# A change to a kernel

A Trainium2 kernel in raw Bass. Each change is traced through the code before it is run; then its result is given, and at the end why.

## The inputs

From the reference program:

~~~python
kernel_name = 'mk_adj_preln_d1_adj_256_747664'
_drawn_inputs = setup_inputs
def setup_inputs(seed: int = 0):
    np.random.seed(seed)
    _w = jnp.asarray
    def _rec_inputs():
        import jax
        import jax.numpy as jnp
        _gk = jax.random.key(seed)
        x = -0.0005207 + 1.001 * jax.random.normal(jax.random.fold_in(_gk, 1), (8192, 256), jnp.float32)
        _a = jax.random.bernoulli(jax.random.fold_in(_gk, 2), 0.00195312, (8192, 8192))
        _a = jnp.logical_or(_a, jnp.swapaxes(_a, -1, -2))
        _a = jnp.logical_or(_a, jnp.eye(8192, dtype=bool))
        adj = _a.astype(jnp.int32)
        return x, adj
    x, adj = _rec_inputs()
    def _L0_gnn_setup():
        import jax, jax.numpy as jnp
        import numpy as np
        N, D, H = (8192, 256, 128)
        NEG_BIG = -1000000000.0
        LEAKY_SLOPE = 0.01
        key = jax.random.key(seed)
        ks = jax.random.split(key, 6)
        inlayer = jax.random.normal(ks[0], (N, D), jnp.float32)
        inlayer2 = jax.random.normal(ks[1], (N, D), jnp.float32)
        adj_mat = jax.random.randint(ks[2], (N, N), 0, 2, jnp.int32)
        W = jax.random.uniform(ks[3], (H, D), jnp.float32, -1.0, 1.0) * np.float32(np.sqrt(6.0 / (D + H)))
        b = jnp.zeros((H,), jnp.float32)
        w1 = jax.random.uniform(ks[4], (H,), jnp.float32, -1.0, 1.0) * np.float32(np.sqrt(6.0 / (H + 1)))
        b1 = jnp.zeros((1,), jnp.float32)
        w2 = jax.random.uniform(ks[5], (H,), jnp.float32, -1.0, 1.0) * np.float32(np.sqrt(6.0 / (H + 1)))
        b2 = jnp.zeros((1,), jnp.float32)
        return {'inlayer': inlayer, 'inlayer2': inlayer2, 'adj_mat': adj_mat, 'W': W, 'b': b, 'w1': w1, 'b1': b1, 'w2': w2, 'b2': b2}
    _L0_gnn_all = _L0_gnn_setup()
    _L0_gnn_in = {k: v for k, v in _L0_gnn_all.items() if k in ('inlayer2', 'W', 'b', 'w1', 'b1', 'w2', 'b2', )}
    del _L0_gnn_all
    return {
        "x": x,
        "adj": adj,
        "L0_gnn_inlayer2": _L0_gnn_in["inlayer2"],
        "L0_gnn_W": _L0_gnn_in["W"],
        "L0_gnn_b": _L0_gnn_in["b"],
        "L0_gnn_w1": _L0_gnn_in["w1"],
        "L0_gnn_b1": _L0_gnn_in["b1"],
        "L0_gnn_w2": _L0_gnn_in["w2"],
        "L0_gnn_b2": _L0_gnn_in["b2"],
    }
def setup_inputs(seed=0):
    import zlib
    import numpy as np
    out = dict(_drawn_inputs(seed))
    spreads = {'L0_gnn_b': (0.0, 0.657)}
    factors = {}
    for name, (base, spread) in spreads.items():
        noise = np.random.default_rng([zlib.crc32(name.encode()), seed]).standard_normal(out[name].shape)
        drawn = base * np.exp(spread * noise) if base else spread * noise
        out[name] = jnp.asarray(drawn.astype(out[name].dtype))
    for name, factor in factors.items():
        out[name] = (out[name] * factor).astype(out[name].dtype)
    return out
~~~

## The kernel

This version passes the check below. Parts that the changes do not touch are left out, as marked.

~~~python
from contextlib import ExitStack
import concourse.bass as bass
from concourse import mybir
ALU = mybir.AluOpType
ACT = mybir.ActivationFunctionType
AX = mybir.AxisListType
F32 = mybir.dt.float32
F16 = mybir.dt.float16
BF16 = mybir.dt.bfloat16
I32 = mybir.dt.int32
P = 128
B = 32
Q = P // B
SLOPE = 0.01
EPS = 1e-5
H_SCALE = 2.0 ** 11
W_SCALE = 2.0 ** 15
M_SCALE = 2.0 ** 17
def graph_attention(nc, x, adj, inlayer2, W, b, w1, b1, w2, b2, out):
    N, D = x.shape
    HID = W.shape[0]
    ROWS = N // P
    CHUNK = 4096
    NCH = N // CHUNK
    CQ = CHUNK // Q
    MC = CQ // B
    TS = 8
    NS = ROWS // TS
    SC = MC // TS
    SQ = TS * B
    DV = D + 1
    DVP = D + 32
# ... lines 33 to 36 left out
    AS = 2
# ... lines 38 to 43 left out
    with ExitStack() as ctx:
        def sb(name, shape, dt):
            return ctx.enter_context(nc.sbuf_tensor(name, shape, dt))
        def sem(name):
            return ctx.enter_context(nc.semaphore(name))
        H = sb("H", [P, ROWS, 2, DVP], F16)
        b_word = sb("b_word", [P, NCH * CQ], F32)
# ... lines 51 to 54 left out
        wgt = sb("wgt", [P, NCH, Q, CQ], F32)
        wT = sb("wT", [P, 4, TS, P], F32)
# ... lines 57 to 66 left out
        same = sb("same", [P, B], F32)
        w12 = sb("w12", [P, 2], F32)
        b_col = sb("b_col", [P, 1], F32)
        b12 = sb("b12", [1, 2], F32)
# ... lines 71 to 78 stand in the diff
        low = sb("low", [P, ROWS], F32)
        var_eps = sb("var_eps", [P, ROWS], F32)
        neg_mul = sb("neg_mul", [P, ROWS], F32)
        D_neg = sb("D_neg", [P, ROWS], F32)
        x_sum = sb("x_sum", [P, AS * TS], F32)
        neg_mean = sb("neg_mean", [P, AS * TS], F32)
        square_sum = sb("square_sum", [P, AS * TS], F32)
        minus_half = sb("minus_half", [P, TS], F32)
        rstd = sb("rstd", [P, ROWS], F32)
        D_big = sb("D_big", [P, ROWS], F32)
        D_inv = sb("D_inv", [P, ROWS], F32)
        D_parts = sb("D_parts", [P, ROWS, 2], F16)
# ... lines 91 to 97 stand in the diff
        row0_mask = [[rp[:, 0, :], rp[:, 1, :], acc_room, rp[:, 0, :]], [rp[:, 1, :], rp[:, 0, :], rp[:, 1, :], rp[:, 0, :]]]
        small = ctx.enter_context(nc.psum_tensor("small", [P, 2, 512], F32))
        t_ps = small[:, 0, :]
        hm_ps = small[:, 0, 0:D]
        cst_ps = small[:, 0, 0:2]
# ... lines 103 to 109 stand in the diff
            return words.bitcast(F16).rearrange("p (n e) -> p n e", e=2)[:, :, 0]
        wT_words = wT[:, :, :, :].rearrange("p a t i -> p (a t i)")
        w_hi = upper_half(wT_words).rearrange("p (a t i) -> p a t i", a=4, t=TS)
        w_lo = lower_half(wT_words).rearrange("p (a t i) -> p a t i", a=4, t=TS)
# ... lines 114 to 123 left out
        def in2_stage(k):
            slot = wgt[:, k // 2, :, :].rearrange("p g n -> p (g n)") if k < 4 else \
                adj_sb[:, (k - 4) // 2, :].bitcast(F32)
            return slot[:, (k % 2) * TS * D:(k % 2 + 1) * TS * D].rearrange("p (t d) -> p t d", d=D)
        def x_stage(k):
            strip_room = H[:, TS * k:TS * (k + 1), :, :].rearrange("p t a d -> p (t a d)").bitcast(F32)
            return strip_room[:, RAW:RAW + TS * D].rearrange("p (t d) -> p t d", d=D)
# ... lines 131 to 134 left out
        V = h_f32[:, 1, :, :].rearrange("p t d -> p (t d)").rearrange(
# ... lines 136 to 138 left out
        f_cols = wgt[:, 1, 0:2, :].rearrange("p g n -> p (g n)")
        b_f32 = wgt[:, 1, 2:4, :].rearrange("p g n -> p (g n)")
        w_loaded = sem("w_loaded")
        biases_loaded = sem("biases_loaded")
# ... lines 143 to 148 stand in the diff
        b_rep_ready = sem("b_rep_ready")
        pick_ready = sem("pick_ready")
# ... lines 151 to 153 left out
        u_ready = sem("u_ready")
# ... lines 155 to 165 left out
        b_ps_ready = sem("b_ps_ready")
        b_ready = sem("b_ready")
# ... lines 168 to 178 stand in the diff
        neg_mean_ready = sem("neg_mean_ready")
        square_var_ready = sem("square_var_ready")
        var_ready = sem("var_ready")
# ... lines 182 to 184 left out
        hi_ready = sem("hi_ready")
        lo_ready = sem("lo_ready")
        hi_act_ready = sem("hi_act_ready")
        lo_dve_ready = sem("lo_dve_ready")
        D_column_ready = sem("D_column_ready")
        h_sum_done = sem("h_sum_done")
        h_sum_ready = sem("h_sum_ready")
        h_mean_ps_ready = sem("h_mean_ps_ready")
        adj_loaded = [sem(f"adj_loaded{c}") for c in range(NCH)]
        m_ready = sem("m_ready")
        p_ready = sem("p_ready")
        t_ready = sem("t_ready")
        mm_done = sem("mm_done")
        x_loaded = [sem(f"x_loaded{i}") for i in range(2)]
        fin_step = sem("fin_step")
        scaled = sem("scaled")
# ... lines 201 to 204 left out
        def row_tiles(eng, body, ahead=0):
            body(0, 0, 0)
            for v in range(ahead):
                body(2 * v + 1, 1, v)
                body(2 * v + 2, 0, v + 1)
            with eng.Fori(ahead, ROWS // 2 - 1) as v:
                body(2 * v + 1, 1, v)
                body(2 * v + 2, 0, v + 1)
# ... lines 213 to 218 stand in the diff
                eng.dma_start(stage[B * q:B * (q + 1), :, :], source[k // SC, k % SC, q]).then_inc(signal, 16)
        def load_adj(eng, I, c, quadrants=(0, 2, 1, 3)):
            for q in quadrants:
                eng.dma_start(adj_sb[B * q:B * (q + 1), c, :].rearrange("r (g n) -> r g n", g=Q),
                              adj_q[I, c, q]).then_inc(adj_loaded[c], 16)
        def load_in2(eng, first, end, quadrants):
            for k in range(first, end):
                load_strip(eng, in2_stage(k), in2_q, k, in2_loaded[k], quadrants)
        def load_x(eng, first, end, quadrants):
            for k in range(first, end):
                load_strip(eng, x_stage(k), x_q, k, xs_loaded[k], quadrants)
# ... lines 230 to 239 stand in the diff
        @block.sync
        def _(sp):
            sp.dma_start(W_sb[:, :], W).then_inc(w_loaded, 16)
# ... lines 243 to 248 stand in the diff
            for i in range(2):
                sp.dma_start(x_res[:, i, :], x_rows[i]).then_inc(x_loaded[i], 16)
# ... lines 251 to 257 stand in the diff
                        sp.dma_start(out_rows[I - 2], o_sb[:, par, :]).then_inc(o_stored[par], 16)
                        sp.dma_start(x_res[:, par, :], x_rows[I]).then_inc(x_loaded[par], 16)
            row_tiles(sp, body, ahead=1)
            for i in range(2):
                sp.wait_ge(o_ready, ROWS - 1 + i)
                sp.dma_start(out_rows[ROWS - 2 + i], o_sb[:, i, :]).then_inc(o_stored[i], 16)
            for i in range(2):
                sp.wait_ge(o_stored[i], 16 * ROWS // 2)
        @block.gpsimd
        def _(pool):
            nc.gpsimd.memset(ident[:, :], 0.0).then_inc(zeroed, 1)
            nc.gpsimd.memset(minus_half[:, :], -0.5).then_inc(zeroed, 1)
# ... lines 270 to 280 stand in the diff
                else:
                    pool.wait_ge(var_ready, k - AS + 1)
                nc.gpsimd.tensor_tensor(rstd[:, at], var_eps[:, at], minus_half[:, :], ALU.pow).then_inc(rstd_ready, 1)
            def scale_D():
                pool.wait_ge(D_exp, 1)
# ... lines 286 to 289 left out
            def affine(k):
                at = slice(TS * k, TS * (k + 1))
                pool.wait_ge(rstd_ready, rstd_order.index(k) + 1)
                nc.gpsimd.tensor_tensor(h_mul[:, at], rstd[:, at], D_big[:, at], ALU.mult).then_inc(h_mul_ready, 1)
                if k < AS:
                    pool.wait_ge(neg_mean_ready, k + 1)
                    pool.wait_ge(h_mul_ready, k + 1)
                    nc.gpsimd.tensor_tensor(h_add[:, at], neg_mean[:, at], h_mul[:, at],
                                            ALU.mult).then_inc(h_affine_ready, 1)
                else:
# ... lines 300 to 307 stand in the diff
                nc.gpsimd.tensor_copy(H[:, TS * k:TS * (k + 1), :, D],
# ... lines 309 to 315 stand in the diff
                pool.wait_ge(o_stored[par], 16 * half)
                pool.wait_ge(scaled, I + 1)
                pool.wait_ge(x_loaded[par], 16 * half + 16)
                nc.gpsimd.tensor_tensor(x_res[:, par, :], o_raw[:, par, :], x_res[:, par, :],
                                        ALU.add).then_inc(pool_step, 1)
                nc.gpsimd.tensor_scalar(o_sb[:, par, :], h_mean[:, :], no_nb[:, par:par + 1], None,
                                        ALU.mult).then_inc(pool_step, 1)
# ... lines 323 to 343 stand in the diff
        def _(act):
            act.dma_start(b_col[:, :], b.rearrange("(h o) -> h o", o=1)).then_inc(biases_loaded, 16)
            act.dma_start(b12[:, 0:1], b1.rearrange("(h o) -> h o", o=1)).then_inc(biases_loaded, 16)
            act.dma_start(b12[:, 1:2], b2.rearrange("(h o) -> h o", o=1)).then_inc(biases_loaded, 16)
            first_loads(act, (2, 3))
            def f_to_sbuf(c):
# ... lines 350 to 365 stand in the diff
                                     scale=M_SCALE).then_inc(m_ready, 1)
            def scale_rows(I, par, half):
                act.wait_ge(fin_step, 3 * I + 3)
                if not is_row(I, 0):
                    act.wait_ge(o_ready, I - 1)
                nc.scalar.activation(o_raw[:, par, :], acc[:, par, 0:D], ACT.Copy,
                                     scale=r_den[:, par:par + 1]).then_inc(scaled, 1)
            def values(n):
                act.wait_ge(h_affine_ready, n // 2 + 1)
                if n == HR - 1:
# ... lines 376 to 382 stand in the diff
                    nc.scalar.activation(h_slot(n)[:, t, :], x_stage(n // 2)[:, j % TS, :], ACT.Relu,
                                         scale=h_mul[:, j:j + 1], bias=h_add[:, j:j + 1]).then_inc(h_ready, 1)
            def high_of_values(n):
                act.wait_ge(h_ready, HALF * (n + 1))
                nc.scalar.copy(H[:, HALF * n:HALF * (n + 1), 0, 0:D], h_slot(n)).then_inc(hi_act_ready, 1)
            def x_pass(n, k, func, accum, **kw):
                if n >= HALF:
                    act.wait_ge(x_passes, n - HALF + 1)
                t = n % TS
                nc.scalar.activation(o_room[:, n % HALF, :], x_stage(k)[:, t, :], func,
                                     accum_out=accum[:, TS * k + t:TS * k + t + 1], **kw).then_inc(x_passes, 1)
# ... lines 394 to 472 stand in the diff
                scale_rows(ROWS - 2 + i, i, ROWS // 2 - 1)
        @block.vector
        def _(dve):
            steps = [0]
            def then_wait(ins):
                steps[0] += 1
                ins.then_inc(dve_step, 1)
                dve.wait_ge(dve_step, steps[0])
# ... lines 481 to 500 left out
            for a in range(Q):
                nc.vector.tensor_scalar(V[:, :, B * a:B * (a + 1)].rearrange("p m (o v) -> p m o v", o=2),
# ... lines 503 to 508 stand in the diff
            turn_in2(1)
# ... lines 510 to 518 left out
            def chunk_f(c):
                at = slice(c * ROWS // NCH, (c + 1) * ROWS // NCH)
                dve.wait_ge(f_rows_ready, c + 1)
                dve.wait_ge(in2T_ready, 2 * SC)
                then_wait(nc.vector.transpose(f_cols[:, c * CQ:(c + 1) * CQ], f_rows[:, c * CQ:(c + 1) * CQ]))
                then_wait(nc.vector.tensor_copy(f_col[:, at, :], f_cols[:, c * CQ:(c + 1) * CQ].rearrange(
                    "p (j o v) -> p j o v", o=2, v=B // 2)[:, :, :, 0]))
# ... lines 526 to 575 stand in the diff
                then_wait(nc.vector.tensor_scalar(upper_half(words), upper_half(values), W_SCALE, None, ALU.mult))
# ... lines 577 to 599 stand in the diff
                                        ALU.is_equal).then_inc(fin_step, 1)
            def finish_1(I, par, half):
                dve.wait_ge(fin_step, 3 * I + 1)
                nc.vector.tensor_tensor(den[:, par:par + 1], acc[:, par, D:DV], no_nb[:, par:par + 1],
                                        ALU.add).then_inc(fin_step, 1)
# ... lines 605 to 667 stand in the diff
                def next_weights(g, c):
                    if c == 0:
                        weights(I, g, 1)
                    elif not is_row(I, ROWS - 1):
                        weights(I + 1, g, 0)
                for u in range(NS):
                    c, g = divmod(u, Q)
                    if g == 0:
# ... lines 676 to 680 left out
                        if u == 4:
                            finish_previous(finish_2)
                    else:
                        next_weights(g, c)
# ... lines 685 to 695 stand in the diff
            for step in (finish_0, finish_1, finish_2):
                step(ROWS - 1, 1, ROWS // 2 - 1)
        @block.tensor
        def _(pe):
            pe.wait_ge(w_loaded, 3 * 16)
            pe.wait_ge(w_rep_ready, 1)
            for m in range(FM):
                mm = pe.matmul(U_ps[:, 2 * m:2 * (m + 1)], W_rep[:, m, :, :], w12[:, :],
# ... lines 704 to 709 left out
            def f_of_strip(k):
                pe.wait_ge(in2T_ready, 2 * (k + 1))
                for m in range(FM):
                    mm = pe.matmul(rp[:, k // SC, SQ * (k % SC):SQ * (k % SC + 1)], V[:, m, :], in2T[:, k % 2, m, :],
                                   start=(m == 0), stop=(m == FM - 1))
                mm.then_inc(f_done, 1)
            def b_exponents(c):
                pe.wait_ge(f_rows_ready, c + 1)
                for n in range(2):
                    mm = pe.matmul(rp[:, c, n * 512:(n + 1) * 512], f2_of[:, :],
                                   f_rows[:, c * CQ + n * 512:c * CQ + (n + 1) * 512], start=True, stop=True)
                mm.then_inc(b_ps_ready, 1)
            pe.wait_ge(u_ready, Q)
# ... lines 723 to 772 stand in the diff
    import numpy as np
    import concourse.bacc as bacc
# ... lines 775 to 785 left out
~~~

## The check

Each version is built for the chip and then run in the instruction-level simulator with its race detector on. The run must end, and the outputs must be finite and agree with the reference within bounds. A version can fail by a data race, a semaphore race, a deadlock, NaN or inf, wrong values, a read of memory that it has not written, or a refusal by the build. The simulator fills memory that was never written with NaN and refuses most reads of bytes that still belong to an earlier tile.

## Change 1, to the kernel above

~~~diff
--- before.py
+++ after.py
@@ -71,8 +71,7 @@
         ones = sb("ones", [P, P], F32)
         cst = sb("cst", [P, 2], F32)
         f_col = sb("f_col", [P, ROWS, 2], F32)
-        stats = sb("stats", [P, ROWS, 6], F32)
-        mv = sb("mv", [P, ROWS, 2], F32)
+        stats = sb("stats", [P, ROWS, 3], F32)
         tiny = sb("tiny", [P, 8], F32)
         f2_rel = sb("f2_rel", [P, ROWS], F32)
         t_row = sb("t_row", [P, ROWS], F32)
@@ -91,7 +90,7 @@
         D_inv_parts = sb("D_inv_parts", [P, ROWS, 2], F16)
         h_mul = sb("h_mul", [P, ROWS], F32)
         h_add = sb("h_add", [P, ROWS], F32)
-        h_sum = sb("h_sum", [2, D], F32)
+        h_sum = sb("h_sum", [P, D], F32)
         rp = ctx.enter_context(nc.psum_tensor("rp", [P, 2, CQ], F32))
         acc = ctx.enter_context(nc.psum_tensor("acc", [P, 2, 512], F32))
         acc_room = acc[:, :, :].rearrange("p a n -> p (a n)")
@@ -103,7 +102,7 @@
         U_ps = small[:, 1, 0:2 * FM]
         fm_ps = small[0:1, 1, 256:256 + P]
         F_ps = small[:, 1, 384:385]
-        hs_ps = small[0:2, 1, 0:D]
+        hs_ps = small[:, 1, 0:D]
         def upper_half(words):
             return words.bitcast(BF16).rearrange("p (n e) -> p n e", e=2)[:, :, 1]
         def lower_half(words):
@@ -143,6 +142,7 @@
         in2_loaded = [sem(f"in2_loaded{i}") for i in range(NS)]
         xs_loaded = [sem(f"xs_loaded{i}") for i in range(NS)]
         zeroed = sem("zeroed")
+        hs_zeroed = sem("hs_zeroed")
         ident_ready = sem("ident_ready")
         quads_ready = sem("quads_ready")
         ones_ready = sem("ones_ready")
@@ -168,11 +168,11 @@
         low_ready = sem("low_ready")
         t_ps_ready = sem("t_ps_ready")
         c_exp = sem("c_exp")
-        packed = sem("packed")
         D_exp = sem("D_exp")
         D_scaled = sem("D_scaled")
         h_mul_ready = sem("h_mul_ready")
         neg_mul_ready = sem("neg_mul_ready")
+        D_high_ready = sem("D_high_ready")
         D_parts_ready = sem("D_parts_ready")
         stats_ready = sem("stats_ready")
         x_passes = sem("x_passes")
@@ -213,6 +213,25 @@
             body(ROWS - 1, 1, ROWS // 2 - 1)
         def is_row(I, n):
             return type(I) is int and I == n
+        two_rows = ((0, 0, 0), (0, 1, 0), (0, 2, 0), (0, 3, 0), (0, 0, 1), (0, 1, 1), (1, 0, 0), (1, 1, 0),
+                    (1, 2, 0), (1, 3, 0), (0, 2, 1), (0, 3, 1), (1, 0, 1), (1, 1, 1), (1, 2, 1), (1, 3, 1))
+        strip_order = ((0, 0), (0, 1), (0, 2), (0, 3), (1, 0), (1, 1), (1, 2), (0, 4),
+                       (1, 3), (0, 5), (1, 4), (1, 5), (0, 6), (0, 7), (1, 6), (1, 7))
+        def first_two(I):
+            return is_row(I, 0) or is_row(I, 1)
+        def nth_part(I, g, c):
+            return two_rows.index((I, g, c)) + 1 if first_two(I) else 8 * I + (Q * c + g + 1)
+        def nth_strip(I, k):
+            return strip_order.index((I, k)) + 1 if first_two(I) else 8 * I + (k + 1)
+        def wgt_slot(I, c):
+            return I if first_two(I) else c
+        def wT_slot(I, k):
+            return (nth_strip(I, k) - 1) % 4 if first_two(I) else k % 4
+        def wait_high(eng, n):
+            if n % 4 == 0:
+                eng.wait_ge(hi_ready, n // 4 + 1)
+            else:
+                eng.wait_ge(hi_act_ready, n - n // 4)
         block = ctx.enter_context(nc.Block())
         def load_strip(eng, stage, source, k, signal, quadrants):
             for q in quadrants:
@@ -230,10 +249,7 @@
         def first_loads(eng, quadrants):
             load_in2(eng, 0, 4, quadrants)
             load_x(eng, 0, 1, quadrants)
-            load_in2(eng, 4, 6, quadrants)
-            load_x(eng, 1, 2, quadrants)
-            load_in2(eng, 6, 8, quadrants)
-            load_x(eng, 2, 4, quadrants)
+            load_in2(eng, 4, 8, quadrants)
         def first_adj(eng, c, quadrants):
             eng.wait_ge(in2T_ready, 2 * (6 + 2 * c))
             load_adj(eng, 0, c, quadrants)
@@ -243,6 +259,7 @@
             sp.dma_start(w12[:, 0:1], w1.rearrange("(h o) -> h o", o=1)).then_inc(w_loaded, 16)
             sp.dma_start(w12[:, 1:2], w2.rearrange("(h o) -> h o", o=1)).then_inc(w_loaded, 16)
             first_loads(sp, (0, 1))
+            load_x(sp, 1, 4, (0, 1))
             first_adj(sp, 0, (0, 1))
             load_x(sp, 4, 8, (0, 1))
             first_adj(sp, 1, (0, 1))
@@ -251,7 +268,7 @@
             def body(I, par, half):
                 for n in range(NS):
                     if n % Q == Q - 1 and not is_row(I, ROWS - 1):
-                        sp.wait_ge(m_ready, 8 * I + (n + 1))
+                        sp.wait_ge(m_ready, nth_part(I, Q - 1, n // Q))
                         load_adj(sp, I + 1, n // Q)
                     if n == NS - 1 and not (is_row(I, 0) or is_row(I, 1)):
                         sp.wait_ge(o_ready, I - 1)
@@ -270,11 +287,11 @@
             pool.wait_ge(zeroed, 2)
             nc.gpsimd.affine_select(out=ident[:, :], in_=ident[:, :], compare_op=ALU.not_equal, fill=1.0, base=0,
                                     pattern=[[-1, P]], channel_multiplier=1).then_inc(ident_ready, 1)
-            rstd_order = (0, 2, 3, 1, 4, 5, 6, 7)
+            rstd_order = (0, 2, 1, 3, 4, 5, 6, 7)
             def rstds(k):
                 at = slice(TS * k, TS * (k + 1))
                 if k < AS:
-                    pool.wait_ge(x_passes, TS * (AS + k + 1))
+                    pool.wait_ge(x_passes, 2 * TS * (k + 1))
                     nc.gpsimd.tensor_scalar(var_eps[:, at], square_sum[:, at], 1.0 / D, EPS, ALU.mult,
                                             ALU.add).then_inc(square_var_ready, 1)
                     pool.wait_ge(square_var_ready, k + 1)
@@ -300,8 +317,18 @@
                     nc.gpsimd.tensor_tensor(neg_mul[:, at], rstd[:, at], D_neg[:, at], ALU.mult).then_inc(neg_mul_ready, 1)
                     pool.wait_ge(neg_mul_ready, k - AS + 1)
                     pool.wait_ge(h_mul_ready, k + 1)
-                    nc.gpsimd.tensor_tensor(h_add[:, at], mv[:, at, 0], neg_mul[:, at],
+                    nc.gpsimd.tensor_tensor(h_add[:, at], stats[:, at, 1], neg_mul[:, at],
                                             ALU.mult).then_inc(h_affine_ready, 1)
+            def parts_of_D():
+                pool.wait_ge(D_exp, 2)
+                nc.gpsimd.tensor_copy(D_parts[:, :, 0], D_big[:, :]).then_inc(D_high_ready, 1)
+                nc.gpsimd.tensor_copy(D_inv_parts[:, :, 0], D_inv[:, :]).then_inc(D_high_ready, 1)
+                pool.wait_ge(D_high_ready, 1)
+                nc.gpsimd.tensor_tensor(D_parts[:, :, 1], D_big[:, :], D_parts[:, :, 0],
+                                        ALU.subtract).then_inc(D_parts_ready, 1)
+                pool.wait_ge(D_high_ready, 2)
+                nc.gpsimd.tensor_tensor(D_inv_parts[:, :, 1], D_inv[:, :], D_inv_parts[:, :, 0],
+                                        ALU.subtract).then_inc(D_parts_ready, 1)
             def D_column(k):
                 pool.wait_ge(h_ready, TS * (k + 1))
                 pool.wait_ge(D_parts_ready, 1)
@@ -309,7 +336,7 @@
                                       D_parts[:, TS * k:TS * (k + 1), :]).then_inc(D_column_ready, 1)
             def low_of_values(n):
                 pool.wait_ge(h_ready, HALF * (n + 1))
-                pool.wait_ge(hi_ready, n // 2 + 1)
+                wait_high(pool, n)
                 nc.gpsimd.tensor_tensor(H[:, HALF * n:HALF * (n + 1), 1, 0:D], h_slot(n),
                                         H[:, HALF * n:HALF * (n + 1), 0, 0:D], ALU.subtract).then_inc(lo_ready, 1)
             def finish(I, par, half):
@@ -323,21 +350,40 @@
                 pool.wait_ge(pool_step, 2 * I + 2)
                 nc.gpsimd.tensor_tensor(o_sb[:, par, :], o_sb[:, par, :], x_res[:, par, :],
                                         ALU.add).then_inc(o_ready, 1)
-            for k in (0, 2, 3, 1):
-                rstds(k)
+            rstds(0)
+            rstds(2)
+            rstds(1)
             scale_D()
-            for k in range(4):
-                affine(k)
+            affine(0)
+            affine(1)
+            parts_of_D()
             low_of_values(0)
+            D_column(0)
+            rstds(3)
+            affine(2)
             rstds(4)
+            D_column(1)
+            affine(3)
+            low_of_values(2)
             affine(4)
-            D_column(0)
-            for k in range(1, NS):
-                low_of_values(2 * k)
-                if k + 4 < NS:
-                    rstds(k + 4)
-                    affine(k + 4)
-                D_column(k)
+            rstds(5)
+            D_column(2)
+            low_of_values(4)
+            affine(5)
+            low_of_values(6)
+            D_column(3)
+            rstds(6)
+            rstds(7)
+            D_column(4)
+            low_of_values(8)
+            affine(6)
+            D_column(5)
+            low_of_values(10)
+            affine(7)
+            D_column(6)
+            low_of_values(12)
+            D_column(7)
+            low_of_values(14)
             pool.wait_ge(h_mean_done, 1)
             row_tiles(pool, finish, ahead=1)
         @block.scalar
@@ -350,16 +396,21 @@
                 act.wait_ge(f_done, SC * (c + 1))
                 nc.scalar.copy(f_rows[:, c * CQ:(c + 1) * CQ], rp[:, c, :]).then_inc(f_rows_ready, 1)
             def b_of_chunk(c):
-                act.wait_ge(b_ps_ready, c + 1)
+                act.wait_ge(b_ps_ready, 2 - c)
                 nc.scalar.activation(b_f32[:, c * CQ:(c + 1) * CQ], rp[:, c, :], ACT.Exp, scale=1.0 - SLOPE,
                                      bias=tiny[:, 3:4]).then_inc(b_ready, 1)
             def mask_part(I, g, c):
-                if not is_row(I, 0):
-                    act.wait_ge(p_ready, 8 * I + (Q * c + g - 7))
-                if is_row(I, 0) and c == 0 and g < 2:
-                    act.wait_ge(b_ready, g + 1)
-                if is_row(I, 0) and Q * c + g >= 3:
-                    act.wait_ge(p_ready, (1, 2, 4, 5, 6)[Q * c + g - 3])
+                n = Q * c + g
+                if is_row(I, 0) and n < 2:
+                    act.wait_ge(b_ready, 2 - g)
+                if is_row(I, 0) and n >= 3:
+                    act.wait_ge(p_ready, nth_part(0, *((0, 0), (1, 0), (3, 0), (0, 1), (1, 1))[n - 3]))
+                if is_row(I, 1):
+                    act.wait_ge(p_ready, 1)
+                if is_row(I, 2):
+                    act.wait_ge(p_ready, nth_part(1, g, c))
+                if not (first_two(I) or is_row(I, 2)):
+                    act.wait_ge(p_ready, 8 * I + (n - 7))
                 act.wait_ge(adj_loaded[c], 16 * Q * (I + 1))
                 place = row0_mask[c][g] if is_row(I, 0) else mask[:, c, g * CQ:(g + 1) * CQ]
                 nc.scalar.activation(place, adj_sb[:, c, g * CQ:(g + 1) * CQ], ACT.Relu,
@@ -376,7 +427,7 @@
                     act.wait_ge(x_passes, 2 * TS * AS)
                 if n >= HR:
                     m = n - HR
-                    act.wait_ge(hi_act_ready if m % 2 else hi_ready, m // 2 + 1)
+                    wait_high(act, m)
                     act.wait_ge(lo_dve_ready if m % 2 else lo_ready, m // 2 + 1)
                 for t in range(HALF):
                     j = HALF * n + t
@@ -394,79 +445,96 @@
             def sums(k):
                 act.wait_ge(xs_loaded[k], 64)
                 for t in range(TS):
-                    x_pass(TS * k + t, k, ACT.Copy, x_sum)
-                act.wait_ge(x_passes, TS * (k + 1))
+                    x_pass(2 * TS * k + t, k, ACT.Copy, x_sum)
+                act.wait_ge(x_passes, 2 * TS * k + TS)
                 nc.scalar.mul(neg_mean[:, TS * k:TS * (k + 1)], x_sum[:, TS * k:TS * (k + 1)],
                               -1.0 / D).then_inc(neg_mean_ready, 1)
             def squares(k):
                 act.wait_ge(neg_mean_ready, k + 1)
                 for t in range(TS):
-                    x_pass(TS * (AS + k) + t, k, ACT.Square, square_sum, bias=neg_mean[:, TS * k + t:TS * k + t + 1])
+                    x_pass(2 * TS * k + TS + t, k, ACT.Square, square_sum, bias=neg_mean[:, TS * k + t:TS * k + t + 1])
             sums(0)
-            sums(1)
+            load_x(act, 1, 2, (2, 3))
+            squares(0)
+            load_x(act, 2, 3, (2, 3))
+            load_x(act, 3, 4, (2, 3))
             f_to_sbuf(0)
             first_adj(act, 0, (2, 3))
             load_x(act, 4, 5, (2, 3))
-            squares(0)
+            sums(1)
             f_to_sbuf(1)
+            squares(1)
             load_x(act, 5, 6, (2, 3))
-            squares(1)
-            load_x(act, 6, 8, (2, 3))
             act.wait_ge(f2_rel_ready, 1)
             nc.scalar.activation(D_big[:, :], f2_rel[:, :], ACT.Exp, scale=SLOPE).then_inc(D_exp, 1)
             nc.scalar.activation(D_inv[:, :], f2_rel[:, :], ACT.Exp, scale=-SLOPE).then_inc(D_exp, 1)
             act.wait_ge(f_offset_ready, 1)
+            b_of_chunk(1)
             b_of_chunk(0)
-            b_of_chunk(1)
-            first_adj(act, 1, (2, 3))
+            values(0)
             act.wait_ge(t_ps_ready, 1)
             nc.scalar.activation(c_f32[:, :].rearrange("p (c q m) -> p q c m", c=NCH, q=Q),
                                  t_ps[:, 0:Q * ROWS].rearrange("p (q c m) -> p q c m", q=Q, c=NCH),
                                  ACT.Exp).then_inc(c_exp, 1)
-            values(0)
             mask_part(0, 0, 0)
+            mask_part(0, 1, 0)
+            load_x(act, 6, 7, (2, 3))
+            mask_part(0, 2, 0)
             values(1)
-            mask_part(0, 1, 0)
+            mask_part(0, 3, 0)
+            values(2)
+            values(3)
+            load_x(act, 7, 8, (2, 3))
             high_of_values(1)
-            mask_part(0, 2, 0)
-            values(2)
-            mask_part(0, 3, 0)
+            high_of_values(2)
+            first_adj(act, 1, (2, 3))
+            values(4)
+            values(5)
+            high_of_values(3)
+            high_of_values(5)
+            values(6)
             mask_part(0, 0, 1)
-            values(3)
-            values(4)
-            high_of_values(3)
             mask_part(0, 1, 1)
-            values(5)
-            values(6)
-            high_of_values(5)
+            high_of_values(6)
             values(7)
+            mask_part(1, 0, 0)
+            high_of_values(7)
+            mask_part(1, 1, 0)
+            mask_part(1, 2, 0)
+            mask_part(1, 3, 0)
+            mask_part(0, 2, 1)
+            mask_part(0, 3, 1)
             values(8)
-            high_of_values(7)
             values(9)
-            mask_part(0, 2, 1)
+            values(10)
             high_of_values(9)
-            mask_part(0, 3, 1)
-            values(10)
             values(11)
+            high_of_values(10)
+            mask_part(1, 0, 1)
+            high_of_values(11)
+            mask_part(1, 1, 1)
+            mask_part(1, 2, 1)
             values(12)
-            high_of_values(11)
+            mask_part(1, 3, 1)
             values(13)
-            mask_part(1, 0, 0)
             high_of_values(13)
             values(14)
             values(15)
-            mask_part(1, 1, 0)
+            high_of_values(14)
+            mask_part(2, 0, 0)
             high_of_values(15)
-            mask_part(1, 2, 0)
-            mask_part(1, 3, 0)
-            act.wait_ge(packed, 1)
-            for g in range(Q):
-                mask_part(1, g, 1)
+            mask_part(2, 1, 0)
+            mask_part(2, 2, 0)
+            mask_part(2, 3, 0)
+            scale_rows(0, 0, 0)
             def body(I, par, half):
-                if not (is_row(I, 0) or is_row(I, 1)):
-                    for c in range(NCH):
-                        for g in range(Q):
+                if first_two(I):
+                    return
+                for c in range(NCH):
+                    for g in range(Q):
+                        if not (is_row(I, 2) and c == 0):
                             mask_part(I, g, c)
+                if not is_row(I, 2):
                     scale_rows(I - 2, par, half - 1)
             row_tiles(act, body, ahead=1)
             for i in range(2):
@@ -503,6 +571,8 @@
                                         U_ps.rearrange("p (m o) -> p m o", m=FM).unsqueeze(3)
                                         .broadcast_to([P, FM, 2, B // 2]),
                                         quads[:, B * a:B * a + 1], None, ALU.mult).then_inc(u_ready, 1)
+            dve.wait_ge(u_ready, Q)
+            nc.vector.memset(hs_ps, 0.0).then_inc(hs_zeroed, 1)
             dve.wait_ge(cst_ps_ready, 1)
             nc.vector.tensor_copy(cst[:, :], cst_ps).then_inc(u_ready, 1)
             dve.wait_ge(ident_ready, 1)
@@ -526,50 +596,48 @@
                 then_wait(nc.vector.reduce_max(tiny[:, 6 + c:7 + c], f_col[:, at, 1], AX.X))
                 if c == 1:
                     nc.vector.tensor_tensor(tiny[:, 0:1], tiny[:, 6:7], tiny[:, 7:8], ALU.max).then_inc(f_max_part, 1)
+            pair_stats = stats[:, :, :].rearrange("p (j e) s -> p j (e s)", e=2)
             def raw_stats(first, end):
-                for j in range(first, end):
+                for j in range(first, end, 2):
                     if j == first or j % TS == 0:
                         dve.wait_ge(xs_loaded[j // TS], 64)
-                    nc.vector.bn_stats(out=stats[:, j, :], in_=x_stage(j // TS)[:, j % TS, :]).then_inc(stats_ready, 1)
-            def mean_var(k):
+                    nc.vector.bn_stats(out=pair_stats[:, j // 2, :],
+                                       in_=x_stage(j // TS)[:, j % TS:j % TS + 2, :].rearrange("p t d -> p d t")
+                                       ).then_inc(stats_ready, 1)
+            def variance(k):
                 at = slice(TS * k, TS * (k + 1))
-                dve.wait_ge(stats_ready, TS * (k - AS + 1))
-                for j in range(TS * k, TS * (k + 1)):
-                    ins = nc.vector.bn_aggr(out=mv[:, j, :], in_=stats[:, j, :])
-                then_wait(ins)
-                nc.vector.tensor_scalar(var_eps[:, at], mv[:, at, 1], EPS, None, ALU.add).then_inc(var_ready, 1)
+                dve.wait_ge(stats_ready, TS // 2 * (k - AS + 1))
+                nc.vector.tensor_scalar(var_eps[:, at], stats[:, at, 2], 1.0 / D, EPS, ALU.mult,
+                                        ALU.add).then_inc(var_ready, 1)
             for k in range(2, NS):
                 turn_in2(k)
-            raw_stats(16, 28)
-            mean_var(2)
             chunk_f(0)
-            raw_stats(28, 31)
+            raw_stats(16, 20)
+            raw_stats(20, 24)
             chunk_f(1)
-            raw_stats(31, 32)
-            mean_var(3)
+            variance(2)
             dve.wait_ge(u_ready, Q + 1)
             then_wait(nc.vector.tensor_tensor(tiny[:, 4:5], cst[:, 0:1], cst[:, 1:2], ALU.add))
             dve.wait_ge(fm_ps_ready, 1)
             nc.vector.reduce_max(tiny[0:1, 1:2], fm_ps, AX.X).then_inc(f_max_ready, 1)
-            raw_stats(32, 34)
+            raw_stats(24, 28)
             dve.wait_ge(F_ps_ready, 1)
             then_wait(nc.vector.tensor_copy(tiny[:, 2:3], F_ps))
             nc.vector.tensor_scalar(f2_rel[:, :], f_col[:, :, 1], tiny[:, 2:3], None,
                                     ALU.subtract).then_inc(f2_rel_ready, 1)
             nc.vector.tensor_scalar(tiny[:, 3:4], F_ps, SLOPE - 1.0, None, ALU.mult).then_inc(f_offset_ready, 1)
+            raw_stats(28, 32)
             then_wait(nc.vector.tensor_tensor(tiny[:, 5:6], tiny[:, 4:5], tiny[:, 2:3], ALU.add))
             then_wait(nc.vector.tensor_scalar(t_row[:, :], f_col[:, :, 0], tiny[:, 5:6], 1.0 - SLOPE, ALU.add, ALU.mult))
             nc.vector.tensor_scalar(low[:, :], t_row[:, :], -1.0, 0.0, ALU.mult, ALU.min).then_inc(low_ready, 1)
-            raw_stats(34, 40)
-            mean_var(4)
-            raw_stats(40, 44)
+            variance(3)
             def high_of_values(n):
                 dve.wait_ge(h_ready, HALF * (n + 1))
                 nc.vector.tensor_copy(H[:, HALF * n:HALF * (n + 1), 0, 0:D], h_slot(n)).then_inc(hi_ready, 1)
             def low_of_values(n):
                 at = slice(HALF * n, HALF * (n + 1))
                 dve.wait_ge(h_ready, HALF * (n + 1))
-                dve.wait_ge(hi_act_ready, n // 2 + 1)
+                wait_high(dve, n)
                 nc.vector.tensor_tensor(H[:, at, 1, 0:D], h_slot(n), H[:, at, 0, 0:D],
                                         ALU.subtract).then_inc(lo_dve_ready, 1)
             def pack(words, values):
@@ -577,23 +645,27 @@
                 return nc.vector.scalar_tensor_tensor(out=lower_half(words), in0=values, scalar=W_SCALE,
                                                       in1=upper_half(words), op0=ALU.mult, op1=ALU.subtract)
             def pack_b(c):
-                dve.wait_ge(b_ready, c + 1)
+                dve.wait_ge(b_ready, 2 - c)
                 return pack(b_word[:, c * CQ:(c + 1) * CQ], b_f32[:, c * CQ:(c + 1) * CQ])
             def weights(I, g, c):
-                dve.wait_ge(m_ready, 8 * I + (Q * c + g + 1))
+                dve.wait_ge(m_ready, nth_part(I, g, c))
+                if first_two(I) and c == 1 and g == 0:
+                    dve.wait_ge(t_ready, nth_strip(I, 3))
+                if is_row(I, 2) and c == 0 and g == 0:
+                    dve.wait_ge(t_ready, nth_strip(0, 7))
                 shown = row0_mask[c][g] if is_row(I, 0) else mask[:, c, g * CQ:(g + 1) * CQ]
-                nc.vector.scalar_tensor_tensor(out=wgt[:, c, g, :], in0=b_word[:, c * CQ:(c + 1) * CQ],
+                nc.vector.scalar_tensor_tensor(out=wgt[:, wgt_slot(I, c), g, :], in0=b_word[:, c * CQ:(c + 1) * CQ],
                                                scalar=c_word[:, bass.ds(Q * I + g, 1)],
                                                in1=shown, op0=ALU.max, op1=ALU.min).then_inc(p_ready, 1)
             def turn(I, k):
                 c, s = divmod(k, SC)
-                dve.wait_ge(p_ready, 8 * I + Q * (c + 1))
-                if not (is_row(I, 0) and k < 4):
-                    dve.wait_ge(mm_done, 8 * I + (k - 3) if k >= 3 else 8 * I - (3 - k))
-                nc.vector.transpose(wT[:, k % 4, :, :].rearrange("p t (g r) -> p g t r", g=Q),
-                                    wgt[:, c, :, s * SQ:(s + 1) * SQ]).then_inc(t_ready, 1)
+                dve.wait_ge(p_ready, nth_part(I, Q - 1, c))
+                if not (first_two(I) and nth_strip(I, k) <= 4):
+                    dve.wait_ge(mm_done, nth_strip(I, k) - 4)
+                nc.vector.transpose(wT[:, wT_slot(I, k), :, :].rearrange("p t (g r) -> p g t r", g=Q),
+                                    wgt[:, wgt_slot(I, c), :, s * SQ:(s + 1) * SQ]).then_inc(t_ready, 1)
             def finish_0(I, par, half):
-                dve.wait_ge(mm_done, 8 * I + 8)
+                dve.wait_ge(mm_done, nth_strip(I, NS - 1))
                 if not is_row(I, 0):
                     dve.wait_ge(o_ready, I - 1)
                 nc.vector.tensor_scalar(no_nb[:, par:par + 1], acc[:, par, D:DV], 0.0, None,
@@ -605,63 +677,77 @@
             def finish_2(I, par, half):
                 dve.wait_ge(fin_step, 3 * I + 2)
                 nc.vector.reciprocal(r_den[:, par:par + 1], den[:, par:par + 1]).then_inc(fin_step, 1)
+            then_wait(pack_b(1))
             then_wait(pack_b(0))
+            high_of_values(0)
             dve.wait_ge(c_exp, 1)
             then_wait(pack(c_word[:, :], c_f32[:, :]))
-            pack_b(1).then_inc(packed, 1)
-            high_of_values(0)
+            raw_stats(32, 36)
             weights(0, 0, 0)
+            raw_stats(36, 40)
+            raw_stats(40, 44)
+            weights(0, 1, 0)
+            variance(4)
             raw_stats(44, 48)
-            mean_var(5)
-            weights(0, 1, 0)
             weights(0, 2, 0)
-            high_of_values(2)
-            dve.wait_ge(D_scaled, 2)
-            then_wait(nc.vector.tensor_copy(D_parts[:, :, 0], D_big[:, :]))
-            then_wait(nc.vector.tensor_copy(D_inv_parts[:, :, 0], D_inv[:, :]))
-            nc.vector.tensor_tensor(D_parts[:, :, 1], D_big[:, :], D_parts[:, :, 0], ALU.subtract).then_inc(D_parts_ready, 1)
-            nc.vector.tensor_tensor(D_inv_parts[:, :, 1], D_inv[:, :], D_inv_parts[:, :, 0],
-                                    ALU.subtract).then_inc(D_parts_ready, 1)
+            weights(0, 3, 0)
             low_of_values(1)
-            weights(0, 3, 0)
+            turn(0, 0)
             raw_stats(48, 52)
-            turn(0, 0)
-            weights(0, 0, 1)
+            turn(0, 1)
+            variance(5)
+            turn(0, 2)
+            raw_stats(52, 56)
             high_of_values(4)
             low_of_values(3)
-            raw_stats(52, 56)
-            mean_var(6)
+            low_of_values(5)
+            turn(0, 3)
             raw_stats(56, 60)
-            turn(0, 1)
-            high_of_values(6)
-            low_of_values(5)
+            weights(0, 0, 1)
+            weights(0, 1, 1)
             raw_stats(60, 64)
-            mean_var(7)
-            turn(0, 2)
-            weights(0, 1, 1)
-            high_of_values(8)
+            weights(1, 0, 0)
             low_of_values(7)
-            turn(0, 3)
-            weights(0, 2, 1)
-            low_of_values(9)
-            high_of_values(10)
-            weights(0, 3, 1)
-            turn(0, 4)
-            high_of_values(12)
-            low_of_values(11)
-            turn(0, 5)
-            turn(0, 6)
-            low_of_values(13)
-            high_of_values(14)
-            dve.wait_ge(t_ready, 4)
-            weights(1, 0, 0)
-            turn(0, 7)
-            low_of_values(15)
+            variance(6)
             weights(1, 1, 0)
             weights(1, 2, 0)
             weights(1, 3, 0)
+            turn(1, 0)
+            variance(7)
+            turn(1, 1)
+            turn(1, 2)
+            high_of_values(8)
+            weights(0, 2, 1)
+            weights(0, 3, 1)
+            low_of_values(9)
+            turn(0, 4)
+            turn(1, 3)
+            turn(0, 5)
+            weights(1, 0, 1)
+            low_of_values(11)
+            weights(1, 1, 1)
+            weights(1, 2, 1)
+            weights(1, 3, 1)
+            turn(1, 4)
+            high_of_values(12)
+            turn(1, 5)
+            turn(0, 6)
+            low_of_values(13)
+            turn(0, 7)
+            turn(1, 6)
+            low_of_values(15)
+            weights(2, 0, 0)
+            weights(2, 1, 0)
+            weights(2, 2, 0)
+            weights(2, 3, 0)
+            turn(1, 7)
+            finish_0(0, 0, 0)
+            finish_1(0, 0, 0)
+            finish_2(0, 0, 0)
+            dve.wait_ge(h_sum_done, 1)
+            nc.vector.tensor_scalar(h_sum[:, :], hs_ps, 1.0 / (H_SCALE * N), None, ALU.mult).then_inc(h_sum_ready, 1)
             def body(I, par, half):
-                if is_row(I, 0):
+                if first_two(I):
                     return
                 def finish_previous(step):
                     step(I - 1, 1 - par, half - 1 + par)
@@ -685,11 +771,7 @@
                         turn(I, u)
                         if u == 3:
                             finish_previous(finish_0)
-                    if is_row(I, 1) and u == 1:
-                        dve.wait_ge(h_sum_done, 1)
-                        nc.vector.tensor_scalar(h_sum[:, :], hs_ps, 1.0 / (H_SCALE * N), None,
-                                                ALU.mult).then_inc(h_sum_ready, 1)
-                    if is_row(I, 1) and u == 2:
+                    if is_row(I, 2) and u == 2:
                         dve.wait_ge(h_mean_ps_ready, 1)
                         nc.vector.tensor_copy(h_mean[:, :], hm_ps).then_inc(h_mean_done, 1)
             row_tiles(dve, body, ahead=1)
@@ -723,50 +805,61 @@
             for k in range(NS):
                 f_of_strip(k)
             pe.wait_ge(f2_of_ready, 1)
-            b_exponents(0)
+            b_exponents(1)
             pe.wait_ge(ident_ready, 1)
             pe.wait_ge(f_max_part, 1)
             pe.wait_ge(u_ready, Q + 1)
             pe.transpose(fm_ps, tiny[:, 0:1], ident[:, :]).then_inc(fm_ps_ready, 1)
             pe.wait_ge(f_max_ready, 1)
             pe.matmul(F_ps, ones[0:1, :], tiny[0:1, 1:2], start=True, stop=True).then_inc(F_ps_ready, 1)
-            b_exponents(1)
+            b_exponents(0)
             pe.wait_ge(low_ready, 1)
             pe.wait_ge(pick_ready, Q + 1)
             for q in range(Q):
                 mm = pe.matmul(t_ps[:, ROWS * q:ROWS * (q + 1)], pick[:, q, :], low[:, :], start=True, stop=True)
             mm.then_inc(t_ps_ready, 1)
             def products(I, par, k):
-                pe.wait_ge(t_ready, 8 * I + (k + 1))
+                pe.wait_ge(t_ready, nth_strip(I, k))
+                if is_row(I, 0):
+                    pe.wait_ge(hi_ready, k // 2 + 1)
+                    pe.wait_ge(hi_act_ready, 2 * (k + 1) - (k // 2 + 1))
+                    for part in (lo_ready, lo_dve_ready, D_column_ready):
+                        pe.wait_ge(part, k + 1)
+                slot = wT_slot(I, k)
                 for t in range(TS):
                     j = TS * k + t
                     for part in range(2):
-                        pe.matmul(acc[:, par, 0:DV], w_hi[:, k % 4, t, :], H[:, j, part, 0:DV],
+                        pe.matmul(acc[:, par, 0:DV], w_hi[:, slot, t, :], H[:, j, part, 0:DV],
                                   start=(j == 0 and part == 0), stop=False)
-                    mm = pe.matmul(acc[:, par, 0:DV], w_lo[:, k % 4, t, :], H[:, j, 0, 0:DV],
+                    mm = pe.matmul(acc[:, par, 0:DV], w_lo[:, slot, t, :], H[:, j, 0, 0:DV],
                                    start=False, stop=(j == ROWS - 1))
                 mm.then_inc(mm_done, 1)
             def sum_of_values(k):
-                pe.wait_ge(D_parts_ready, 2)
-                for j in range(TS * k, TS * (k + 1)):
-                    for part in range(2):
-                        mm = pe.matmul(hs_ps, D_inv_parts[:, j, :], H[:, j, part, 0:D],
-                                       start=(j == 0 and part == 0), stop=(j == ROWS - 1 and part == 1))
+                if k == 0:
+                    pe.wait_ge(D_parts_ready, 2)
+                    pe.wait_ge(hs_zeroed, 1)
+                for part in range(2):
+                    for j in range(TS * k, TS * (k + 1)):
+                        a = B * (j % Q)
+                        mm = pe.matmul(hs_ps[a:a + 2, :], D_inv_parts[:, j, :], H[:, j, part, 0:D],
+                                       start=(j < Q and part == 0), stop=(j >= ROWS - Q and part == 1))
                 return mm
+            for I, k in strip_order:
+                products(I, I, k)
+                if I == 0:
+                    mm = sum_of_values(k)
+                    if k == NS - 1:
+                        mm.then_inc(h_sum_done, 1)
+            pe.wait_ge(h_sum_ready, 1)
+            pe.matmul(hm_ps, ones[:, :], h_sum[:, :], start=True, stop=True).then_inc(h_mean_ps_ready, 1)
+            pe.wait_ge(scaled, 1)
             def body(I, par, half):
+                if first_two(I):
+                    return
                 for k in range(NS):
                     if k == NS - 1:
                         pe.wait_ge(scaled, I)
-                    if is_row(I, 0):
-                        for part in (hi_ready, hi_act_ready, lo_ready, lo_dve_ready, D_column_ready):
-                            pe.wait_ge(part, k + 1)
                     products(I, par, k)
-                    if is_row(I, 0):
-                        mm = sum_of_values(k)
-                if is_row(I, 0):
-                    mm.then_inc(h_sum_done, 1)
-                    pe.wait_ge(h_sum_ready, 1)
-                    pe.matmul(hm_ps, ones[0:2, :], h_sum[:, :], start=True, stop=True).then_inc(h_mean_ps_ready, 1)
             row_tiles(pe, body)
 _INS = ["x", "adj", "L0_gnn_inlayer2", "L0_gnn_W", "L0_gnn_b", "L0_gnn_w1", "L0_gnn_b1", "L0_gnn_w2", "L0_gnn_b2"]
 def kernel(**inputs):
~~~

### Trace

1. Hunks in order.
- `stats` shrinks to [P, ROWS, 3] and `mv` goes.
- `h_sum` grows to [P, D]; `hs_ps` becomes all partitions of `small` bank 1, columns 0:D.
- `hs_zeroed` and `D_high_ready` are added; `packed` goes.
- `two_rows`, `strip_order`, `nth_part`, `nth_strip`, `wgt_slot`, `wT_slot` and `wait_high` appear.
- Load order, SP's `m_ready` waits, and Pool's order with `parts_of_D` change.
- ACT: `b_of_chunk` order, `mask_part` waits, `x_pass` numbering, and a hand-written prologue for rows 0, 1 and part of 2.
- DVE: the memset of `hs_ps`, paired `bn_stats`, the highs split 1:3, a new prologue, and `body` returning for rows 0 and 1.
- PE: a prologue over `strip_order`, four-quadrant value sums, a 128-row `h_sum` matmul, and `body` with `if first_two(I): return`; the call `row_tiles(pe, body)` is unchanged.

2. Does the paired `bn_stats` keep its meaning? The input is two rows read as `p d t`, so even elements are row j and odd ones row j+1. Six outputs land in `pair_stats[:, j//2, :]`, i.e. three words per row. The old input of 256 becomes 512 elements. If the triples are count, mean and sum of squares, `stats[:, at, 1]` is the mean and `stats[..., 2] / D` the variance, which `variance` uses. The Trainium skill does not say how the instruction splits elements. Counts: 8 rows give 4 increments, and `TS // 2 * (k - AS + 1)` gives 4 at k=2 and 24 at k=7; 24 are issued (rows 16 to 63). The counts agree.

3. `hs_ps`: the memset waits `u_ready` Q, so `U_ps` in the same columns has been read. PE's next bank 1 write, `fm_ps`, waits `u_ready` Q+1, raised by the DVE copy behind the memset, and `f_max_part`. Starts: j=0..3, part 0, hit quadrants 0, 32, 64 and 96 once each. The Trainium skill's PSUM page makes a zero region the bank × the quadrants written, so no start clears another group's bits. Stops fall on j=60..63, part 1. Partitions not written keep the memset's zero, so `h_sum` holds 8 live rows and zeros. `ones[:, :]` must be filled on all partitions; its fill is left out.

4. Do increment orders match `two_rows`? DVE weights: 000, 010, 020, 030, 001, 011, 100, 110, 120, 130, 021, 031, 101, 111, 121, 131. This is the tuple, and ACT's `mask_part` calls come in the same order. Turns: 0/0 to 0/3, 1/0, 1/1, 1/2, 0/4, 1/3, 0/5, 1/4, 1/5, 0/6, 0/7, 1/6, 1/7; equal to `strip_order`. Both semaphores end at 16, and row 2 resumes at `8 * 2 + 1`.

5. `wgt` reuse: row 0 uses slot 0 for both chunks. `weights(0,0,1)` waits `t_ready` 4, which is turn(0,3). `weights(1,0,1)` waits 9, turn(1,3). `weights(2,0,0)` waits 14, turn(0,7). All three are earlier DVE instructions, so none can deadlock.

6. Highs: ACT issues 1, 2, 3, 5, 6, 7, 9, 10, 11, 13, 14, 15; `n - n//4` gives 1..12. DVE issues 0, 4, 8, 12; `n//4 + 1` gives 1..4. PE for k=7 waits `hi_ready` 4 and `hi_act_ready` 12. Right. For k=0 it waits 1 and 1, covering n=0 and 1.

7. Mask waits: row 0, n=3..7 waits parts 1, 2, 4, 5, 6. SP waits `m_ready` 4, then 12, then 10 and 16; each adjacency load for row 1 or 2 is issued after its buffer's masks are read. ACT's row 2, c=0 masks need the load behind `m_ready` 10, already raised. No cycle appears.

8. Row 0's scaling: ACT's prologue runs `scale_rows(0,0,0)`, needing `fin_step` 3 from DVE, which waits `mm_done` at 14. PE then waits `h_sum_ready` 1 and `scaled` 1. DVE's `h_sum` comes after its finishes. This closes. ACT's later calls scale row I-2 from I=3, then 62 and 63: every row once.

9. Which rows does each engine's loop cover? In `row_tiles`, `body(0, 0, 0)` is Python, `for v in range(ahead)` unrolls, and `eng.Fori(ahead, ROWS // 2 - 1)` supplies a runtime v. SP, Pool, ACT and DVE pass `ahead=1`, so their rows 1 and 2 are ints. PE's call is `row_tiles(pe, body)`, with ahead=0.
- `body(0,0,0)`: `first_two(0)` is true and it returns.
- No unrolled trip.
- `Fori(0, 31)`, first trip: `body(2 * v + 1, 1, v)`, where I is an expression whose value is 1. `is_row` demands `type(I) is int`, so it is false, `first_two(I)` is false, and nothing returns.
So PE issues `products(1, 1, k)` for k=0..7 a second time, after the prologue loop already did row 1.

10. What orders that second pass? Its wait is `t_ready` ≥ 8·1 + k + 1 = 9..16, and `t_ready` may already be 16. At k=7 it waits `scaled` 1, already met. It reads `wT` slot k % 4 = 0, 1, 2, 3, 0...
DVE in body(2) runs turn(2,0), writing slot 0 after `mm_done` ≥ 17-4 = 13; turn(2,1), (2,2) and (2,3) wait 14, 15 and 16. The prologue alone brings `mm_done` to 16. So DVE's write of slot 0 and PE's repeated read of slot 0 have nothing between them: PE needs only `t_ready` 9, DVE only `mm_done` 13.

11. `acc[:, 1, :]` as well: DVE's `finish_0` of row 1 waits `mm_done` nth_strip(1,7)=16 and reads `acc[:, 1, D:DV]`. PE's repeated row 1 restarts that same bank with `start=True`, waiting only for `scaled` 1 (row 0). Matmul writes and the DVE read are unordered, the bank conflict that the Trainium skill's PSUM page calls a collision. ACT's scaling of row 1 reads it too.

12. Later effects: `mm_done` runs 8 ahead of DVE's expectation for every later row, so `finish_0` and `turn` pass a row early. No wait becomes unreachable, because PE only adds increments; a hang is not the first outcome.

13. Weighing: the prologue orders trace consistently; the fill of `ones` and the `bn_stats` split stay unseen but plausible. The repeated row 1 on PE follows from printed lines on every schedule, and leaves `wT` and `acc` bank 1 accesses unordered. Wrong values would follow, but the race detector should meet the unordered pair first. Forecast: a data race between PE's second row 1 and DVE's row 2 turn or row 1 finish.

Verdict before the run: it fails with a data race (chance of passing: 4 in 100).

### Result

The version failed with a data race.

~~~text
RaceCondition: Single-core race (core 0)
READ(wT) without proper synchronization with prior op WRITE(wT) which is DVE instruction #140, but this READ is only synchronized with DVE instructions through #139.
Prior Instruction I-1244 : DVE StreamTranspose wait:S[mm_done]>=13 out=[dt.float32@wT_set:[[4096, 128], [32, 4], [128, 8], [1, 32]]] in=[dt.float32@wgt_set:[[8192, 128], [1024, 4], [1, 256]]]  update:S[t_ready]++1
Current Instruction I-2297 :  PE Matmult wait:S[t_ready]>=R[PE_tmp_2294] out=[dt.float32@acc_set+512:[[1024, 128], [1, 257]]] in=[dt.float16@H_set:[[36864, 128], [1, 257]], dt.bfloat16@wT_set+1:[[8192, 128], [2, 128]]] start_tensor_calc=True stop_tensor_calc=False tile_size=(128, 128) tile_position=(0, 0) 
~~~

## Trying a fix

Steps 9 and 10 found it. I-1244 waits `mm_done` 13: DVE's `turn(2,0)` into `wT` slot 0. I-2297 waits `t_ready` against a PE register and starts `acc` at +512: the loop's repeated row 1. PE's `row_tiles` call needs row 1 as a Python int, as the other engines have.

~~~diff
--- before.py
+++ after.py
@@ -861,5 +861,5 @@
                         pe.wait_ge(scaled, I)
                     products(I, par, k)
-            row_tiles(pe, body)
+            row_tiles(pe, body, ahead=1)
 _INS = ["x", "adj", "L0_gnn_inlayer2", "L0_gnn_W", "L0_gnn_b", "L0_gnn_w1", "L0_gnn_b1", "L0_gnn_w2", "L0_gnn_b2"]
 def kernel(**inputs):
~~~

With `ahead=1`, PE returns for rows 0 and 1 and issues row 2 with `t_ready` 17 to 24, behind the turns into the same slots. `mm_done` is 16 before row 2 and 24 after it. Row 2 restarts bank 0 after `scaled` 1; its last strip waits `scaled` 2, which guards row 3's restart and closes because row 1's finishes, with the turns ahead of them, need only `mm_done` 17, and PE has raised 23 by then. The risk is a later fault in lines left out or wrong paired statistics. Chance of passing: 88 in 100.

The patched version passed the check.

The run confirms that the check passes once PE's loop skips row 1; the patched version was not run on a chip. The patch cures the fault: the repeated products are gone, and no wait was added. It gives up nothing of the change; it only hands rows 1 and 2 to PE's body as Python ints. `row_tiles(pe, body)` was the only printed call without `ahead=1`.

## Why change 1 failed

A row peeled into a prologue is skipped only where the loop body sees its number as a Python int, because `is_row` requires `type(I) is int`. Before the change PE had no prologue for row 1: its loop computed the row once, and each `turn` waited for the products of the strip that last used its slot.

A chip would be harmed too (not run): the repeat can multiply row 2's weights into row 1's `acc` bank, and it can write that bank while DVE reads it, which the Trainium skill's PSUM page calls a collision.

The trace in hindsight. The forecast was right, by the right cause. Step 9 decided it, by comparing PE's call with the callers that pass `ahead=1` and with the type test; step 10 gave the exact pair of accesses. Recounted: `strip_order` positions 4, 9, 14 and 16, part waits 1, 2, 4, 5, 6, the SP waits 4, 12, 10, 16, and 24 `bn_stats` increments all agree.

Step 2 rested on a guess about the triples, and step 3 on the left-out fill of `ones`; the patched version keeps both, so the check accepts them. Step 11's second conflict, on `acc` bank 1, and step 12's surplus of 8 in `mm_done` are absent from the patched version.

To carry over. When the first rows are peeled into a hand-written prologue and the loop body skips them by a Python type test, check for every engine that the loop helper unrolls those rows as ints. A call left unchanged can turn a row into a runtime value and run it twice.
